# A change to a kernel

A Trainium2 kernel in raw Bass. Each change is traced through the code before it is run; then its result is given, and at the end why.

## The inputs

The reference program's inputs, by name, type and shape:

~~~text
x: float32 [3125, 128]
src: int32 [103125]
dst: int32 [103125]
edge_attr_2: float32 [103125, 2]
edge_attr_32: float32 [103125, 32]
edge_type_16: int32 [103125]
edge_type_2: int32 [103125]
edge_weight: float32 [103125]
L0_gnn_Wq: float32 [128, 128]
L0_gnn_Wk: float32 [128, 128]
L0_gnn_Wv: float32 [128, 128]
L0_gnn_rel_q: float32 [2, 128]
L0_gnn_rel_k: float32 [2, 128]
L0_gnn_rel_v: float32 [2, 128]
L0_gnn_Wt: float32 [32, 128]
L0_gnn_bt: float32 [128]
L0_gnn_Wd1: float32 [2, 64]
L0_gnn_bd1: float32 [64]
L0_gnn_Wd2: float32 [64, 8]
L0_gnn_bd2: float32 [8]
L0_gnn_decay_scale: float32 [8]
L0_gnn_c_mag: float32 []
L0_gnn_hyp_beta: float32 [8]
L0_gnn_logit_alpha: float32 [8]
L0_gnn_Wo: float32 [128, 128]
L0_gnn_bo: float32 [128]
L0_gnn_g1: float32 [128]
L0_gnn_be1: float32 [128]
L0_gnn_g2: float32 [128]
L0_gnn_be2: float32 [128]
L0_gnn_Wf1: float32 [128, 512]
L0_gnn_bf1: float32 [512]
L0_gnn_Wf2: float32 [512, 128]
L0_gnn_bf2: float32 [128]
L1_gnn_W1: float32 [128, 128]
L1_gnn_w2: float32 [128]
L2_gnn_W1: float32 [258, 128]
L2_gnn_b1: float32 [128]
L2_gnn_gamma: float32 [128]
L2_gnn_beta: float32 [128]
L2_gnn_W2: float32 [128, 128]
L2_gnn_b2: float32 [128]
L3_gnn_edge_emb_W: float32 [16, 32]
L3_gnn_msg_W: float32 [128, 160]
L3_gnn_msg_b: float32 [128]
L3_gnn_upd_W: float32 [128, 128]
L3_gnn_upd_b: float32 [128]
L3_gnn_ln_g: float32 [128]
L3_gnn_ln_b: float32 [128]
~~~

## The kernel

This version passes the check below. Parts that the changes do not touch are left out, as marked.

~~~python
from contextlib import ExitStack
import numpy as np
import concourse.bass as bass
from concourse import mybir
F32 = mybir.dt.float32
I32 = mybir.dt.int32
BF16 = mybir.dt.bfloat16
ALU = mybir.AluOpType
ACT = mybir.ActivationFunctionType
AX = mybir.AxisListType.X
P = 128
N, D = 3125, 128
# ... lines 13 to 31 left out
EW = TT * P
# ... lines 33 to 57 left out
        self.e, self.sem, self.n = e, sem, 0
# ... lines 59 to 66 left out
class Signals:
    def __init__(self, sem):
# ... lines 69 to 90 left out
        self.radius_dve = sem("radius_dve")
        self.radius_act = sem("radius_act")
        self.m_scale = sem("m_scale")
        self.lists_set = sem("lists_set")
# ... lines 95 to 154 left out
        self.types3 = sem("types3")
        self.relu3 = sem("relu3")
        self.pos_ix = sem("pos_ix")
        self.pos_counted = sem("pos_counted")
        self.pos_ends = sem("pos_ends")
        self.join_rows_pe = sem("join_rows_pe")
        self.join_rows = sem("join_rows")
        self.join_arg = sem("join_arg")
        self.join_exp = sem("join_exp")
        self.join_scan = sem("join_scan")
        self.join_rep = sem("join_rep")
        self.join_num = sem("join_num")
        self.join_back_pe = sem("join_back_pe")
        self.join_back = sem("join_back")
        self.ffn_pe = sem("ffn_pe")
        self.ffn_act = sem("ffn_act")
        self.d_x = sem("d_x")
        self.d_prep = sem("d_prep")
        self.d_weights = sem("d_weights")
        self.d_wd = sem("d_wd")
        self.d_w2 = sem("d_w2")
        self.d_frow = sem("d_frow")
        self.d_halves = sem("d_halves")
        self.d_lists = sem("d_lists")
        self.d_first = sem("d_first")
        self.d_stage = [sem(f"d_stage{s}") for s in range(NS)]
        self.d_dst = sem("d_dst")
        self.d_dec = sem("d_dec")
        self.d_rows = [sem(f"d_rows{s}") for s in range(2)]
        self.d_hl = [sem(f"d_hl{s}") for s in range(2)]
        self.d_runs = [sem(f"d_runs{s}") for s in range(2)]
        self.d_gs = [sem(f"d_src_rows{s}") for s in range(RING)]
        self.d_gd = [sem(f"d_dst_rows{s}") for s in range(RING_D)]
        self.d_win = [sem(f"d_window{s}") for s in range(RING_W)]
        self.d_hlt = [sem(f"d_hlt{s}") for s in range(2)]
        self.d_y = [sem(f"d_y{s}") for s in range(2)]
        self.d_hin = [sem(f"d_h_rows{s}") for s in range(RING)]
        self.d_acc = [sem(f"d_acc{i}") for i in range(NACC)]
        self.d_pos = sem("d_positions")
        self.d_pos_keys = [sem(f"d_position_keys{s}") for s in range(2)]
        self.d_nodeg = sem("d_node_gathers")
        self.d_carry = sem("d_carry")
        self.d_ends = sem("d_ends")
# ... lines 198 to 203 stand in the diff
        def sb(name, shape, dt=F32):
            return ctx.enter_context(nc.sbuf_tensor(name, shape, dt))
        def dram(name, shape, dt=F32):
            return nc.dram_tensor(name, shape, dt).ap()
        g = Signals(lambda name: ctx.enter_context(nc.semaphore(name)))
        bank = [ctx.enter_context(nc.psum_tensor(f"bank{i}", [P, 512], F32)) for i in range(8)]
        src0 = dram("src_table0", [NET * N, 3 * D])
        dst0 = dram("dst_table0", [NET * N, 2 * D])
        tab1 = dram("table1", [N, D + 1])
        tab2a = dram("table2a", [N, D])
        tab2b = dram("table2b", [N + NET, D])
        dst_win = dram("dst_window_table", [N + NET, 2 * D])
        tab3 = dram("table3", [N, D])
        W_Y = (D + 2 * H, D + 2, None, D)
        y_rows = {L: dram(f"y_rows{L}", [EW, W_Y[L]]) for L in (0, 1, 3)}
        c_rows = {L: dram(f"carry_rows{L}", [TT, W_Y[L]]) for L in (0, 1, 3)}
        h_rows = dram("h_rows", [EW, D])
        acc_rows = [dram(f"acc_rows{i}", [N + P, D + 1]) for i in range(NACC)]
        dst_keys = dram("dst_keys", [TC * P, P])
        dst_hl = dram("dst_hl", [3, TC * P * P], BF16)
        src_hl = dram("src_hl", [2, TC * P * P], BF16)
        dec_rows = dram("dec_rows", [NDEC, TC * P * P], BF16)
        run_rows = dram("run_rows", [2, TC * P, P])
        t16_row = dram("t16_row", [1, TC * P * P])
        ea2_rows = dram("ea2_rows", [2, TC * P * P])
        first_last = dram("first_last", [2, TC * P])
        end_pos = dram("end_pos", [NB * P + 1])
        ident = sb("ident", [P, P])
        lower = sb("lower", [P, P])
        ones = sb("ones", [P, P])
        hilo_w = sb("hilo_w", [2, P], BF16)
        win_w = sb("win_w", [3, P], BF16)
        win_node = sb("win_node", [P, NBLK])
        win_ix = sb("win_ix", [P, NBLK], I32)
        is_node = sb("is_node", [P, 1])
        all_near = sb("all_near", [1, 2], I32)
        junk = sb("junk", [P, 1])
        node_id = sb("node_id", [P, NB])
        iota16 = sb("iota16", [NT16, 1])
        rep8 = sb("rep8", [H, D])
        edge_ok = sb("edge_ok", [P, TPB])
        X = sb("X", [P, NB, D])
        Hn = sb("Hn", [P, NB, D])
        stat = sb("stat", [P, 8, NB])
# ... lines 248 to 322 left out
        parts_v = arena_b[:, 2 * TC * P:4 * TC * P].bitcast(BF16).rearrange("p (k c f) -> p k c f", k=4, c=TC)
        type_h = arena_b[:, 6 * TC * P:6 * TC * P + TC * P // 2].bitcast(BF16).rearrange("p (c f) -> p c f", c=TC)
        src_c, dst_c, src_t, dst_t = (tmp_f[:, i] for i in (4, 5, 0, 1))
        rF, rB = (tmp_f[:, i] for i in (4, 5))
        first_r, last_r = hid[0][0:1, 0:TC * P], hid[1][0:1, 0:TC * P]
        wd = tlog[0][0:1, :, :].rearrange("p k f -> p (k f)")[:, 0:3 * HID].rearrange("p (k f) -> p k f", k=3)
        w_left = tlog[0][0:1, :, :].rearrange("p k f -> p (k f)")[:, 3 * HID:6 * HID].rearrange("p (k f) -> p k f", k=3)
        w_part = tlog[1][0:1, :, :].rearrange("p k f -> p (k f)")[:, 0:9 * HID // 2].bitcast(BF16).rearrange("p (i k f) -> p i k f", i=3, k=3)
        zero_rows = Wt4[0:1, D:3 * D].rearrange("p (y d) -> p y d", y=NET)
        dec_t = [rows4[s][0:NDEC, 0:TPB * P // 2].bitcast(BF16) for s in range(2)]
        nodeh = same[0][:, :, :].rearrange("p t f -> p (t f)")[:, 0:4 * NB * H].rearrange("p (k n) -> p k n", k=4)
        hidT = [arena_a[:, s * 2048:(s + 1) * 2048].rearrange("p (c n) -> p c n", c=4) for s in range(2)]
        TB = arena_a[:, 0:NB * (D + 1)].rearrange("p (b w) -> p b w", b=NB)
        e2 = arena_b[:, 0:TC * 2 * P].rearrange("p (c f) -> p c f", c=TC)
        e2s = arena_b[:, TC * 2 * P:2 * TC * 2 * P].rearrange("p (k c f) -> p k c f", k=2, c=TC)
        ZB = -(-NB // 2)
        zeros = arena_b[:, 2 * TC * 2 * P:2 * TC * 2 * P + ZB * (D + 1)].rearrange("p (b w) -> p b w", b=ZB)
        hb_ = [ybuf[s][:, :, 0:D] for s in range(2)]
        sums, squares = bank[6][0:1, :], bank[7][0:1, :]
        bn = relb[0:1, :, :].rearrange("p y (k f) -> p (y k) f", f=D)
        gb = Wqkv[0:1, 0:2 * D].rearrange("p (k f) -> p k f", k=2)
        bnr = Wf1[:, 0:2 * D].rearrange("p (k f) -> p k f", k=2)
        AB = [v.rearrange("p (b w) -> p b w", b=NB) for v in
              [arena_a[:, j * NB * (D + 1):(j + 1) * NB * (D + 1)] for j in range(NACC - 1)] + [arena_b[:, 0:NB * (D + 1)]]]
        te, cnt, end, start, lastp = (npos[:, i, :] for i in range(5))
        pos_w = 4096
        first_pos = {True: arena_b[:, pos_w:pos_w + TT], False: first_row}
        keys_pos = {True: [arena_b[:, pos_w + TT + i * P:pos_w + TT + (i + 1) * P] for i in range(2)],
                    False: [YE_flat[:, i * P:(i + 1) * P] for i in range(2)]}
        s_ = lambda i: stat[:, i, :]
        def stage_views(s):
            return (arena_a[:, s * 1024:s * 1024 + 768].rearrange("p (y w) -> p y w", y=NET),
                    arena_a[:, s * 1024 + 768:(s + 1) * 1024])
        def rows_of(L):
            wy = W_Y[L]
            return (YE_flat[:, 0:NB * wy].rearrange("p (b w) -> p b w", b=NB),
                    CE_flat[:, 0:NB * wy].rearrange("p (b w) -> p b w", b=NB),
                    arena_b[:, 0:TC * wy].rearrange("p (c w) -> p c w", c=TC))
        join_work = arena_b[:, TC * WMAX:TC * WMAX + 5 * TT].rearrange("p (k t) -> p k t", k=5)
        def edge_rows(table, k):
            return table[k * TPB * P:(k + 1) * TPB * P, :].rearrange("(t p) w -> p t w", p=P)
        def key_slice(k):
# ... lines 365 to 370 stand in the diff
            e.dma_start(dst_view[:, 0:TC - 1, :], ap[0:c6 * w].rearrange("(c p f) -> p c f", p=P, f=P * w)).then_inc(sem, 16)
            e.dma_start(dst_view[0:rest, TC - 1, :], ap[c6 * w:FULL * P * w].rearrange("(p f) -> p f", f=P * w)).then_inc(sem, 16)
            e.dma_start(dst_view[rest:rest + 1, TC - 1, 0:TAIL * w], ap[FULL * P * w:E * w].unsqueeze(0)).then_inc(sem, 16)
        def sp_feature_rows(e, names):
            for i, n_ in enumerate(names):
                e.dma_start(frow[:, i, :], row_bc(a[n_])).then_inc(g.d_frow, 16)
        def sp_store_nodes(e, tab, view, sem):
            e.dma_start(tab[0:(NB - 1) * P, :].rearrange("(b p) w -> p b w", p=P), view[:, 0:NB - 1, :]).then_inc(sem, 16)
            e.dma_start(tab[(NB - 1) * P:N, :], view[0:NLAST, NB - 1, :]).then_inc(sem, 16)
        def sp_prologue(e):
            e.wait_ge(g.pads_set, 1)
            e.dma_start(X[:, 0:NB - 1, :], a["x"][0:(NB - 1) * P, :].rearrange("(b p) d -> p b d", p=P)).then_inc(g.d_x, 16)
            e.dma_start(X[0:NLAST, NB - 1, :], a["x"][(NB - 1) * P:N, :]).then_inc(g.d_x, 16)
            e.wait_ge(g.pads_set, 2)
            sp_load_tiled(e, g.d_prep, keys_i[:, SRC], a["src"], 1)
            sp_load_tiled(e, g.d_prep, keys_i[:, DST], a["dst"], 1)
            sp_load_tiled(e, g.d_prep, keys_i[:, TY2], a["edge_type_2"], 1)
            sp_load_tiled(e, g.d_prep, keys_i[:, TY16], a["edge_type_16"], 1)
            sp_load_tiled(e, g.d_prep, keys_f[:, WGT], a["edge_weight"], 1)
            for i, n_ in enumerate(("Wq", "Wk", "Wv")):
                e.dma_start(Wqkv[:, i * D:(i + 1) * D], a["L0_gnn_" + n_]).then_inc(g.d_weights, 16)
            for i, n_ in enumerate(("rel_q", "rel_k", "rel_v")):
                e.dma_start(relb[:, :, i * D:(i + 1) * D], row_bc(a["L0_gnn_" + n_])).then_inc(g.d_weights, 16)
            e.dma_start(btb[:, :], row_bc(a["L0_gnn_bt"])).then_inc(g.d_weights, 16)
            e.wait_ge(g.pads_set, 3)
            for i in range(4):
                e.dma_start(Wt4[i * T_DIM:(i + 1) * T_DIM, i * D:(i + 1) * D], a["L0_gnn_Wt"]).then_inc(g.d_weights, 16)
            e.dma_start(wd[:, 0, :], a["L0_gnn_Wd1"][0:1, :]).then_inc(g.d_weights, 16)
            e.dma_start(wd[:, 1, :], row_bc(a["L0_gnn_bd1"], 1)).then_inc(g.d_weights, 16)
            e.dma_start(wd[:, 2, :], a["L0_gnn_Wd1"][1:2, :]).then_inc(g.d_weights, 16)
            e.dma_start(Wd2a[0:HID, :], a["L0_gnn_Wd2"]).then_inc(g.d_weights, 16)
            e.dma_start(Wd2a[HID:HID + 1, :], row_bc(a["L0_gnn_bd2"], 1)).then_inc(g.d_weights, 16)
            e.dma_start(hrow[:, 0, :], row_bc(a["L0_gnn_decay_scale"])).then_inc(g.d_weights, 16)
            for t in range(TPB):
                e.dma_start(scale_col[t * H:(t + 1) * H, :], col(a["L0_gnn_decay_scale"])).then_inc(g.d_weights, 16)
            e.dma_start(hrow[:, 1, :], row_bc(a["L0_gnn_logit_alpha"])).then_inc(g.d_weights, 16)
            e.dma_start(hrow[:, 2, :], row_bc(a["L0_gnn_hyp_beta"])).then_inc(g.d_weights, 16)
            e.dma_start(cmag[:, 0:1], a["L0_gnn_c_mag"].unsqueeze(0).broadcast_to([P, 1])).then_inc(g.d_weights, 16)
            e.dma_start(wsq[:, 0, :], a["L0_gnn_Wo"]).then_inc(g.d_weights, 16)
            for j, table in enumerate((src_hl, dst_hl)):
                e.wait_ge(g.lists_set, j + 1)
                for i in range(2):
                    e.dma_start(table[i, :].rearrange("(c p f) -> p c f", p=P, f=P), parts_v[:, 2 * j + i]).then_inc(g.d_halves, 16)
            e.wait_ge(g.lists_set, 3)
            e.dma_start(dst_hl[2, :].rearrange("(c p f) -> p c f", p=P, f=P), type_h).then_inc(g.d_halves, 16)
            e.wait_ge(g.lists_set, 4)
# ... lines 417 to 419 left out
            e.wait_ge(g.lists_set, 5)
# ... lines 421 to 427 left out
            e.wait_ge(g.lists_set, 6)
# ... lines 429 to 471 left out
        def sp_store_sums(e, L, k, layers):
            s = k % 2
            e.wait_ge(g.sums_out, 4 * (layers * NBLK + k + 1))
            e.dma_start(edge_rows(y_rows[L], k), ybuf[s][:, :, 0:W_Y[L]]).then_inc(g.d_y[s], 16)
# ... lines 476 to 555 left out
        def sp_join(e, L, j, phase, layers):
# ... lines 557 to 560 left out
            lasts = y_rows[L].rearrange("(t e) w -> t e w", e=P)[:, P - 1, :]
# ... lines 562 to 598 left out
        def sp_l2_store_h(e, k):
            s = k % 2
            e.wait_ge(g.addend_used, 2 * (NBLK + k + 1))
            e.dma_start(edge_rows(h_rows, k), hb_[s]).then_inc(g.d_y[s], 16)
# ... lines 603 to 626 left out
        def sp_l2_h_in(e, k):
            r = k % RING
            if k >= RING:
                e.wait_ge(g.relu2, k - RING + 1)
            e.dma_start(GS[r][:, :, 0:D], edge_rows(h_rows, k)).then_inc(g.d_hin[r], 16)
        def sp_l2_sums(e):
            for s in range(2):
                e.wait_ge(g.d_y[s], lane_base(s, 2, 3, 16))
            e.wait_ge(g.dve_through, 4)
            for n in range(NBLK):
                for j in (0, 1) if n == 0 else (n + 1,):
                    if j < NBLK:
                        sp_load_keys(e, j, src_hl, 2)
                for j in (0, 1, 2) if n == 0 else (n + 2,):
                    if j < NBLK:
                        sp_l2_h_in(e, j)
            e.wait_ge(g.pe_through, 4)
            e.wait_ge(g.act_through, 4)
            e.wait_ge(g.dve_through, 5)
            for j in range(NACC):
                e.wait_ge(g.d_acc[j], 32 * NBLK)
            for j in range(NACC):
                e.dma_start(AB[j], acc_rows[j][0:NB * P, :].rearrange("(b p) w -> p b w", p=P)).then_inc(g.d_hin[j], 16)
        def sp_l3(e):
            e.wait_ge(g.nodes_ready, 8)
            sp_feature_rows(e, ("L3_gnn_msg_b", "L3_gnn_upd_b", "L3_gnn_ln_g", "L3_gnn_ln_b"))
            e.wait_ge(g.proj_used, 49)
            sp_store_nodes(e, tab3, S1, g.d_tab)
            for n in range(NBLK + 2):
                for j in (0, 1) if n == 0 else (n + 1,):
                    if j < NBLK:
                        if j >= 2:
                            e.wait_ge(g.addend_pe, 2 * (2 * NBLK + j - 1))
                        e.dma_start(rows4[j % 2][:, :], t16_row[:, key_slice(j)].broadcast_to([NT16, TPB * P])).then_inc(g.d_rows[j % 2], 16)
                if 0 <= n - 1 < NBLK:
                    sp_load_keys(e, n - 1, dst_hl, 3)
                if n >= 2:
                    sp_store_sums(e, 3, n - 2, 3)
        def sync(e):
            sp_prologue(e)
            e.wait_ge(g.windows_ready, 1)
            sp_wait_tables0(e)
            flag = e.value_load(all_near[0:1, 0:1], min_val=0, max_val=1)
            with e.If(flag != 0):
                sp_l0_windows(e)
# ... lines 672 to 677 stand in the diff
            flag = e.value_load(all_near[0:1, 0:1], min_val=0, max_val=1)
            with e.If(flag != 0):
                sp_l2_windows(e)
            with e.If(flag != 1):
                sp_l2_any(e)
            e.dma_start(gb[:, 0, :], a["L2_gnn_gamma"].unsqueeze(0)).then_inc(g.d_w2, 16)
            e.dma_start(gb[:, 1, :], a["L2_gnn_beta"].unsqueeze(0)).then_inc(g.d_w2, 16)
            sp_l2_sums(e)
            sp_l3(e)
            sp_join(e, 3, 2, 6, 4)
            e.wait_ge(g.nodes_ready, 10)
            sp_store_nodes(e, out, X, g.d_out)
            e.wait_ge(g.d_out, 32)
        def pool_constants(e):
            own = Chain(e, g.pool_own)
            e.wait_ge(g.consts_set, 1)
            e.affine_select(out=ident[:, :], in_=ident[:, :], compare_op=ALU.not_equal, fill=1.0,
                            base=0, pattern=[[-1, P]], channel_multiplier=1)
            e.affine_select(out=lower[:, :], in_=lower[:, :], compare_op=ALU.is_gt, fill=0.0,
                            base=0, pattern=[[-1, P]], channel_multiplier=1)
            e.affine_select(out=hilo_w[:, :], in_=hilo_w[:, :], compare_op=ALU.is_gt, fill=64.0,
                            base=0, pattern=[[0, P]], channel_multiplier=1)
            e.affine_select(out=is_node[:, :], in_=is_node[:, :], compare_op=ALU.is_ge, fill=0.0,
                            base=WIN - 1, pattern=[[0, 1]], channel_multiplier=-1)
            e.affine_select(out=win_w[:, WIN:P], in_=win_w[:, WIN:P], compare_op=ALU.is_ge, fill=0.0,
                            base=-2, pattern=[[0, NET]], channel_multiplier=1)
            own.step(e.affine_select(out=win_w[:, 0:WIN], in_=win_w[:, 0:WIN], compare_op=ALU.is_ge, fill=0.0,
                                     base=1, pattern=[[0, WIN]], channel_multiplier=-1))
            e.affine_select(out=win_w[:, 0:WIN], in_=win_w[:, 0:WIN], compare_op=ALU.is_gt, fill=64.0,
                            base=0, pattern=[[0, WIN]], channel_multiplier=1)
            own.step(e.affine_select(out=rep8[:, :], in_=rep8[:, :], compare_op=ALU.is_ge, fill=0.0,
                                     base=0, pattern=[[1, D]], channel_multiplier=-DH))
            e.affine_select(out=rep8[:, :], in_=rep8[:, :], compare_op=ALU.is_ge, fill=0.0,
                            base=DH - 1, pattern=[[-1, D]], channel_multiplier=DH)
            e.affine_select(out=edge_ok[:, :], in_=edge_ok[:, :], compare_op=ALU.is_ge, fill=0.0,
                            base=E - 1 - (NBLK - 1) * TPB * P, pattern=[[-P, TPB]], channel_multiplier=-1)
            e.iota(junk[:, :], [[0, 1]], base=N, channel_multiplier=1, allow_small_or_imprecise_dtypes=True)
            e.iota(node_id[:, :], [[P, NB]], base=0, channel_multiplier=1, allow_small_or_imprecise_dtypes=True)
            e.iota(iota16[:, :], [[0, 1]], base=0, channel_multiplier=1, allow_small_or_imprecise_dtypes=True).then_inc(g.consts_ready, 1)
        def pool_gather(e, out_, table, idx, sem):
            e.indirect_dma_start(out_, None, table, bass.IndirectOffsetOnAxis(ap=idx, axis=0)).then_inc(sem, 16)
        def pool_gather_block(e, ring, w, k, table, ix, sems):
            r = k % len(ring)
# ... lines 721 to 759 left out
        def pool_join(e, L, j, phase, layers):
# ... lines 761 to 764 left out
            for b in range(NB):
                pool_gather(e, YE[:, b, :], y_rows[L], end_ix[:, b:b + 1], g.d_nodeg)
# ... lines 767 to 773 left out
                    e.wait_ge(g.gs_used, NBLK + n - RING + 1)
                    e.wait_ge(g.logits_ready, NBLK + n - RING + 1)
                pool_gather_block(e, GS, D + 1, n, tab1, src_ix, g.d_gs)
        def pool_l2_windows(e):
            for n in range(NBLK):
                pool_window(e, n, tab2b, D, 1)
                if n >= RING:
                    e.wait_ge(g.addend_used, 2 * (NBLK + n - RING + 1))
                pool_gather_block(e, GS, D, n, tab2a, src_ix, g.d_gs)
        def pool_l2_any(e):
            for n in range(NBLK):
                if n >= RING:
                    e.wait_ge(g.addend_used, 2 * (NBLK + n - RING + 1))
                pool_gather_block(e, GS, D, n, tab2a, src_ix, g.d_gs)
                if n >= RING_D:
                    e.wait_ge(g.gd_used, NBLK + n - RING_D + 1)
                pool_gather_block(e, GD, D, n, tab2b, dst_ix, g.d_gd)
        def pool_l2_add(e, k):
            s = k % 2
            e.wait_ge(g.targets2, k + 1)
            e.wait_ge(g.sums_out, 4 * (2 * NBLK + k + 1))
            for t in range(TPB):
                j = t % NACC
                added = 2 * k + t // NACC
                if added:
                    e.wait_ge(g.d_acc[j], 16 * added)
                e.indirect_dma_start(acc_rows[j], bass.IndirectOffsetOnAxis(ap=add_ix[k % RING_IX][:, t:t + 1], axis=0),
                                     ybuf[s][:, t, 0:D + 1], None, compute_op=ALU.add).then_inc(g.d_acc[j], 16)
        def pool_l3(e):
            e.wait_ge(g.d_tab, 128)
            for n in range(NBLK):
                if n >= RING:
                    e.wait_ge(g.relu3, n - RING + 1)
                pool_gather_block(e, GS, D, n, tab3, src_ix, g.d_gs)
        def gpsimd(e):
            pool_constants(e)
            sp_wait_tables0(e)
            e.wait_ge(g.cols_act, 6)
            e.wait_ge(g.cols_dve, 6)
            e.wait_ge(g.windows_ready, 1)
            flag = e.value_load(all_near[0:1, 0:1], min_val=0, max_val=1)
            with e.If(flag != 0):
                pool_l0_windows(e)
# ... lines 817 to 822 stand in the diff
            e.wait_ge(g.d_zero, 224)
            flag = e.value_load(all_near[0:1, 0:1], min_val=0, max_val=1)
            with e.If(flag != 0):
                pool_l2_windows(e)
            with e.If(flag != 1):
                pool_l2_any(e)
            for k in range(NBLK):
                pool_l2_add(e, k)
            pool_l3(e)
            pool_join(e, 3, 2, 6, 4)
        def act_norm(e, u, src_v, dst_v, scratch, relu):
            mu, var, neg, shift = (stat[:, i, :] for i in (0, 1, 6, 7))
            e.wait_ge(g.norm_mean, u + 1)
            for b in range(NH_):
                sq = e.activation(scratch[:, b, :], src_v[:, b, :], ACT.Square, bias=neg[:, b:b + 1], accum_out=var[:, b:b + 1])
            sq.then_inc(g.norm_squares, 1)
            e.wait_ge(g.norm_var, u + 1)
            e.activation(var, var, ACT.Sqrt).then_inc(g.norm_std, 1)
            e.wait_ge(g.norm_shift, u + 1)
            for b in range(NH_):
                low = e.activation(dst_v[:, b, :], src_v[:, b, :], ACT.Relu if relu else ACT.Identity,
                                   bias=shift[:, b:b + 1], scale=var[:, b:b + 1])
            low.then_inc(g.norm_low, 1)
        def act_transposed(e, u, dst_):
            for q in range(0, NG, 2):
                w_ = len(group(q)) * P
                e.wait_ge(g.tr_pe, NG * u + q + 1)
                e.activation(dst_[:, 4 * q * P:4 * q * P + w_], bank[4][:, 0:w_], ACT.Copy).then_inc(g.tr_act, 1)
        def act_prologue(e):
            act_norm(e, 0, X[:, :, :], Hn[:, :, :], S2, True)
            act_transposed(e, 0, HT)
            e.wait_ge(g.norm_done, 1)
            e.activation(S2, Hn[:, :, :], ACT.Square).then_inc(g.radius_act, 1)
            e.wait_ge(g.radius_dve, 1)
            e.activation(cmag[:, 2:3], cmag[:, 1:2], ACT.Sqrt).then_inc(g.radius_act, 1)
            e.wait_ge(g.radius_dve, 2)
            e.activation(s_(2), s_(2), ACT.Sqrt).then_inc(g.radius_act, 1)
            e.wait_ge(g.radius_dve, 3)
            e.activation(s_(4), s_(3), ACT.Tanh).then_inc(g.radius_act, 1)
            for i, outs_ in enumerate((src_col, dst_col, src_ix, dst_ix, src_tix, dst_tix)):
                bk = (2 * i + 1) % 4
                w_ = (TC - 4) * P
                e.wait_ge(g.cols_pe, 2 * i + 2)
                e.activation(outs_[:, 4 * P:4 * P + w_], bank[bk][:, 0:w_], ACT.Copy).then_inc(g.cols_act, 1)
            e.wait_ge(g.d_weights, 464)
            e.activation(hrow[:, 3, :], hrow[:, 1, :], ACT.Exp, scale=-1.0).then_inc(g.radius_act, 1)
            e.wait_ge(g.m_scale, 1)
            e.wait_ge(g.d_lists, 288)
            for b in range(NB):
# ... lines 872 to 875 left out
                for y in range(NET):
                    e.activation(stage_s[:, y, 2 * D:3 * D], Hn[:, b, :], ACT.Identity, scale=stat[:, 4, b:b + 1])
                e.activation(stage_w[:, D:2 * D], Hn[:, b, :], ACT.Identity, scale=stat[:, 4, b:b + 1]).then_inc(g.stage_act, 1)
        def act_sums(e, k, w, pair, layers, stored):
# ... lines 880 to 884 left out
            e.activation(ybuf[s][:, 2 * pair:2 * pair + 2, 0:w], bank[bk][:, 0:2 * w].rearrange("p (t f) -> p t f", t=2), ACT.Copy).then_inc(g.sums_out, 1)
# ... lines 886 to 897 left out
        def act_l0_windows(e):
            e.wait_ge(g.d_dec, 192)
            for n in range(NBLK + 3):
# ... lines 901 to 904 left out
                if b0:
# ... lines 906 to 908 left out
                    e.activation(eat[s0][:, :, :], bank[3][:, 0:2 * P].rearrange("p (h f) -> p h f", h=2), ACT.Copy).then_inc(g.eat_ready, 1)
# ... lines 910 to 925 left out
                if b2:
# ... lines 927 to 930 left out
                    e.activation(msg[s2][:, :, D:D + H], v3(bank[6][:, 2 * P:2 * P + R]), ACT.Copy).then_inc(g.exp_ready, 1)
                    e.activation(ybuf[s2][:, :, D + H:D + 2 * H], v3(bank[6][:, P:P + R]), ACT.Copy).then_inc(g.max_copied, 1)
# ... lines 933 to 946 left out
        def act_exponentials(e, k, nh, layers):
# ... lines 948 to 951 left out
            e.activation(ybuf[s][:, :, D + nh:D + 2 * nh], bank[6][:, 128:128 + R].rearrange("p (t h) -> p t h", t=TPB), ACT.Copy).then_inc(g.max_copied, 1)
# ... lines 953 to 955 left out
        def act_l0_any(e):
            for n in range(NBLK + 3):
# ... lines 958 to 960 left out
                if b0:
# ... lines 962 to 964 left out
                    e.activation(eat[s0][:, :, :], bank[4][:, 0:2 * P].rearrange("p (h f) -> p h f", h=2), ACT.Copy).then_inc(g.eat_ready, 1)
# ... lines 966 to 1030 left out
        def act_layer2_head(e):
            act_norm(e, 4, X[:, :, :], Hn[:, :, :], S2, True)
            act_transposed(e, 4, HT)
            for q in range(NG):
                bs = group(q)
                e.wait_ge(g.proj_pe, 4 * NG + q + 1)
                e.activation(S2[:, bs[0]:bs[-1] + 1, :], bank[q % 2][:, 0:len(bs) * P].rearrange("p (b f) -> p b f", b=len(bs)), ACT.Copy).then_inc(g.proj_used, 1)
# ... lines 1038 to 1040 left out
                e.wait_ge(g.addend_used, 2 * (NBLK + k + 1))
                if k >= 2:
                    e.wait_ge(g.stats2_pe, k - 1)
                e.activation(msg[s][:, :, 0:D], hb_[s], ACT.Square).then_inc(g.squares2, 1)
        def act_l2_sums(e):
            e.wait_ge(g.bn_dve, 1)
            e.activation(bn[:, 2, :], bn[:, 2, :], ACT.Sqrt).then_inc(g.bn_act, 1)
            e.wait_ge(g.dve_through, 4)
            for n in range(NBLK + 1):
                if n < NBLK:
                    s = n % 2
                    e.wait_ge(g.scaled2, n + 1)
                    if n >= 2:
                        e.wait_ge(g.sums_pe, 4 * (2 * NBLK + n - 1))
                    e.activation(msg[s][:, :, 0:D], GS[n % RING][:, :, 0:D], ACT.Relu).then_inc(g.relu2, 1)
                if n >= 1:
                    k = n - 1
                    added = tuple((g.d_acc[j], 32 * (k - 1)) for j in range(NACC)) if k >= 2 else ()
                    for pair in range(TPB // 2):
                        act_sums(e, k, D + 1, pair, 2, added)
        def act_l3(e):
            act_transposed(e, 5, HT)
            act_norm(e, 5, X[:, :, :], Hn[:, :, :], S2, True)
            act_transposed(e, 6, HT)
            for n in range(NBLK + 2):
                if 0 <= n - 1 < NBLK:
                    k = n - 1
                    s = k % 2
                    e.wait_ge(g.addend_used, 2 * (2 * NBLK + k + 1))
                    if k >= 2:
                        e.wait_ge(g.sums_pe, 4 * (3 * NBLK + k - 1))
                    e.activation(msg[s][:, :, 0:D], GS[k % RING][:, :, 0:D], ACT.Relu).then_inc(g.relu3, 1)
                if n >= 2:
                    for pair in range(TPB // 2):
                        act_sums(e, n - 2, D, pair, 3, y_stored(n - 2, 3))
        def scalar(e):
            act_prologue(e)
            e.wait_ge(g.windows_ready, 1)
            e.wait_ge(g.l0_prep, 1)
            flag = e.value_load(all_near[0:1, 0:1], min_val=0, max_val=1)
            with e.If(flag != 0):
                act_l0_windows(e)
            with e.If(flag != 1):
# ... lines 1084 to 1089 stand in the diff
            act_join_exp(e, 1, 1)
            act_layer2_head(e)
            flag = e.value_load(all_near[0:1, 0:1], min_val=0, max_val=1)
            with e.If(flag != 0):
                act_l2_squares(e)
            with e.If(flag != 1):
                act_l2_squares(e)
            e.drain().then_inc(g.act_through, 1)
            act_l2_sums(e)
            e.drain().then_inc(g.act_through, 1)
            act_l3(e)
            e.drain().then_inc(g.act_through, 1)
            act_transposed(e, 7, HT)
            act_norm(e, 6, Hn[:, :, :], Hn[:, :, :], S2, False)
        NH_ = NB // 2
        def dve_norm(e, own, u, src_v, dst_v, scratch, relu):
            mu, var, neg, shift = (stat[:, i, :] for i in (0, 1, 6, 7))
            own.step(e.tensor_reduce(mu, src_v, AX, ALU.add))
            e.tensor_scalar(neg, mu, -1.0 / D, None, ALU.mult).then_inc(g.norm_mean, 1)
            e.wait_ge(g.norm_mean, u + 1)
            rest = scratch[:, NH_:NB, :]
            own.step(e.tensor_tensor(rest, src_v[:, NH_:NB, :], bc(neg[:, NH_:NB], 2, D), ALU.add))
            own.step(e.tensor_tensor(rest, rest, rest, ALU.mult))
            own.step(e.tensor_reduce(var[:, NH_:NB], rest, AX, ALU.add))
            e.wait_ge(g.norm_squares, u + 1)
            own.step(e.tensor_scalar(var, var, 1.0 / D, EPS, ALU.mult, ALU.add))
            e.reciprocal(var, var).then_inc(g.norm_var, 1)
            e.wait_ge(g.norm_std, u + 1)
            e.tensor_tensor(shift, neg, var, ALU.mult).then_inc(g.norm_shift, 1)
            e.wait_ge(g.norm_shift, u + 1)
            for b in range(NH_, NB):
                own.mark(e.tensor_scalar(dst_v[:, b, :], src_v[:, b, :], var[:, b:b + 1], shift[:, b:b + 1], ALU.mult, ALU.add))
            own.settle()
            if relu:
                own.step(e.tensor_scalar(dst_v[:, NH_:NB, :], dst_v[:, NH_:NB, :], 0.0, None, ALU.max))
            e.wait_ge(g.norm_low, u + 1)
            e.tensor_copy(stat[:, 5, 0:1], stat[:, 6, 0:1]).then_inc(g.norm_done, 1)
            e.wait_ge(g.norm_done, u + 1)
        def dve_transposed(e, u, dst_):
            for i, q in enumerate(range(1, NG, 2)):
                w_ = len(group(q)) * P
                e.wait_ge(g.tr_pe, NG * u + q + 1)
                e.tensor_copy(dst_[:, 4 * q * P:4 * q * P + w_], bank[5][:, 0:w_]).then_inc(g.tr_dve, 1)
# ... lines 1133 to 1141 left out
        def dve_prologue(e, own):
# ... lines 1143 to 1159 left out
            e.wait_ge(g.radius_act, 1)
# ... lines 1161 to 1163 left out
            e.tensor_scalar(cmag[:, 1:2], cmag[:, 1:2], 1e-15, None, ALU.max).then_inc(g.radius_dve, 1)
            e.wait_ge(g.radius_act, 2)
            own.step(e.reciprocal(cmag[:, 3:4], cmag[:, 2:3]))
            own.step(e.tensor_scalar(cmag[:, 3:4], cmag[:, 3:4], 1.0 - 1e-5, None, ALU.mult))
            e.tensor_reduce(s_(2), S2, AX, ALU.add).then_inc(g.radius_dve, 1)
            e.wait_ge(g.radius_act, 3)
            own.step(e.tensor_scalar(s_(2), s_(2), 1e-15, None, ALU.max))
            e.tensor_scalar(s_(3), s_(2), cmag[:, 2:3], None, ALU.mult).then_inc(g.radius_dve, 1)
            e.wait_ge(g.radius_dve, 3)
            own.step(e.reciprocal(s_(5), s_(3)))
            e.wait_ge(g.radius_act, 4)
# ... lines 1175 to 1190 left out
            for j, key in enumerate((SRC, DST)):
# ... lines 1192 to 1194 left out
                e.tensor_copy(parts_v[:, 2 * j + 1], lo_i[:, 0]).then_inc(g.lists_set, 1)
                e.wait_ge(g.lists_set, j + 1)
            e.tensor_copy(type_h, keys_f[:, TY2]).then_inc(g.lists_set, 1)
# ... lines 1198 to 1219 left out
            e.tensor_scalar(parts_v[:, 3], keys_f[:, TY2], 0.0, None, ALU.is_equal).then_inc(g.lists_set, 1)
# ... lines 1221 to 1225 left out
            e.tensor_copy(w_part[:, 2], w_left).then_inc(g.lists_set, 1)
# ... lines 1227 to 1231 left out
            e.tensor_scalar(rB, rB, BIG, -BIG, ALU.mult, ALU.add).then_inc(g.lists_set, 1)
            e.wait_ge(g.radius_act, 5)
# ... lines 1234 to 1501 left out
        def dve_softmax_rows(e, own, L, nh, u):
# ... lines 1503 to 1509 left out
            own.step(e.tensor_scalar(stat[:, 0, :], has_carry, BIG, -BIG, ALU.mult, ALU.add))
            own.step(e.tensor_tensor(mC, mC, bc(stat[:, 0, :], 2, nh), ALU.add))
# ... lines 1512 to 1552 left out
        def dve_layer1_head(e, own):
# ... lines 1554 to 1559 left out
            own.step(e.tensor_reduce(stat[:, 0, :], S1, AX, ALU.add))
            e.tensor_copy(TB[:, :, D], stat[:, 0, :])
# ... lines 1562 to 1630 left out
        def dve_l2_sums(e, own):
# ... lines 1632 to 1651 left out
            e.drain().then_inc(g.dve_through, 1)
# ... lines 1653 to 1675 left out
        def dve_layer2_tail(e, own):
            cnts, rc, share = stat[:, 2, :], stat[:, 3, :], stat[:, 4, :]
# ... lines 1678 to 1719 left out
                        g_ = GS[r][:, 4 * hf:4 * hf + 4, 0:D]
                        e.wait_ge(g.addend_pe, 2 * (2 * NBLK + k) + hf + 1)
                        e.tensor_tensor(g_, g_, bank[hf][:, :].rearrange("p (t f) -> p t f", t=4), ALU.add).then_inc(g.addend_used, 1)
                if n < NBLK:
                    s = n % 2
                    e.wait_ge(g.d_rows[s], rows_base(s, 2) + 16 * turns(n, 2))
                    e.tensor_scalar(rows4[s][:, :], rows4[s][:, :], iota16[:, 0:1], None, ALU.is_equal).then_inc(g.types3, 1)
                if n >= 2:
                    for hf in range(2):
                        dve_same_half(e, n - 2, hf, dst_col, 3)
        def rows_base(s, layers):
            return lane_base(s, 2, 1, 48) + (16 if s == (NBLK - 1) % 2 else 0) + lane_base(s, 2, layers - 1, 16)
        def dve_layer3_tail(e, own):
            YE, CE, _ = rows_of(3)
            dve_join(e, own, 3, 0, 2)
            own.step(e.tensor_tensor(CE, CE, bc(has_carry, 2, D), ALU.mult))
            own.step(e.tensor_tensor(YE, YE, CE, ALU.add))
            own.step(e.tensor_scalar(stat[:, 0, :], degree, 1.0, None, ALU.max))
            own.step(e.reciprocal(stat[:, 0, :], stat[:, 0, :]))
            own.step(e.tensor_tensor(stat[:, 0, :], stat[:, 0, :], valid, ALU.mult))
            e.tensor_tensor(S1, YE, bc(stat[:, 0, :], 2, D), ALU.mult).then_inc(g.nodes_ready, 1)
            dve_transposed(e, 7, HT)
            for q in range(NG):
                sl, ps, nb = dve_group_view(q)
                e.wait_ge(g.proj_pe, 7 * NG + q + 1)
                e.tensor_tensor(S1[:, sl, :], ps, bc(frow[:, 1, :], 1, nb), ALU.add).then_inc(g.proj_used, 1)
            e.wait_ge(g.proj_used, 8 * NG)
            own.step(e.tensor_tensor(Hn[:, :, :], Hn[:, :, :], S1, ALU.add))
            dve_norm(e, own, 6, Hn[:, :, :], Hn[:, :, :], S2, False)
            own.step(dve_affine(e, own, Hn[:, :, :], frow[:, 2, :], frow[:, 3, :]))
            e.tensor_tensor(X[:, :, :], X[:, :, :], Hn[:, :, :], ALU.add).then_inc(g.nodes_ready, 1)
        def vector(e):
            own = Chain(e, g.dve_own)
            dve_prologue(e, own)
            e.wait_ge(g.l0_prep, 1)
            sp_wait_tables0(e)
            e.wait_ge(g.windows_ready, 1)
            flag = e.value_load(all_near[0:1, 0:1], min_val=0, max_val=1)
            with e.If(flag != 0):
                dve_l0_windows(e, Chain(e, g.dve_own_l0))
            with e.If(flag != 1):
                dve_l0_any(e, Chain(e, g.dve_own_l0))
            e.drain().then_inc(g.dve_through, 1)
# ... lines 1763 to 1768 stand in the diff
            e.wait_ge(g.dve_through, 2)
            dve_layer2_head(e, own)
            flag = e.value_load(all_near[0:1, 0:1], min_val=0, max_val=1)
            with e.If(flag != 0):
                dve_l2_windows(e)
            with e.If(flag != 1):
                dve_l2_any(e)
            e.drain().then_inc(g.dve_through, 1)
            e.wait_ge(g.dve_through, 3)
            dve_l2_sums(e, own)
            e.drain().then_inc(g.dve_through, 1)
            e.wait_ge(g.dve_through, 5)
            dve_layer2_tail(e, own)
            dve_layer3_head(e, own)
            dve_l3(e)
            e.drain().then_inc(g.dve_through, 1)
            e.wait_ge(g.dve_through, 6)
            dve_layer3_tail(e, own)
        def pe_transposed(e, u, src_v):
            for q in range(NG):
                bk = 4 + q % 2
                if q % 2 and (q >= 2 or u):
                    e.wait_ge(g.tr_dve, 3 * u + q // 2)
                if q % 2 == 0 and (q >= 2 or u):
                    e.wait_ge(g.tr_act, 4 * u + q // 2)
                for b in group(q):
                    turned = e.transpose(bank[bk][:, (b % 4) * P:(b % 4 + 1) * P], src_v[:, b, :], ident[:, :])
                turned.then_inc(g.tr_pe, 1)
        def pe_all_transposed(e, u):
            e.wait_ge(g.tr_act, 4 * (u + 1))
            e.wait_ge(g.tr_dve, 3 * (u + 1))
        def pe_turn_weight(e, u, src_, parts=P, width=P):
            if u:
                e.wait_ge(g.trw_dve, u)
            e.transpose(bank[6][0:width, 0:parts], src_, ident[0:parts, 0:parts]).then_inc(g.trw_pe, 1)
        def pe_project(e, u, weight):
            for q in range(NG):
                if q or u:
                    e.wait_ge(g.proj_used, NG * u + max(q - 1, 0))
                for b in group(q):
                    made = e.matmul(bank[q % 2][:, (b % 4) * P:(b % 4 + 1) * P], HT[:, b * P:(b + 1) * P], weight, start=True, stop=True)
                made.then_inc(g.proj_pe, 1)
# ... lines 1811 to 2132 left out
            pe_turn_weight(e, 1, wtmp[:, D:D + T_DIM], width=T_DIM)
            pe_turn_weight(e, 2, emb[:, :], parts=NT16, width=T_DIM)
            pe_turn_weight(e, 3, wtmp[:, 0:D])
            pe_turn_weight(e, 4, wsq[:, 5, :])
            e.wait_ge(g.trw_dve, 5)
            e.matmul(bank[6][0:NT16, 0:D], embT[:, :], We3[:, :], start=True, stop=True).then_inc(g.trw_pe, 1)
            pe_all_transposed(e, 6)
            pe_project(e, 6, wsq[:, 3, :])
        def pe_l3(e):
            e.wait_ge(g.trw_dve, 6)
            e.wait_ge(g.proj_used, 7 * NG)
            for n in range(NBLK + 2):
                if n < NBLK:
                    s = n % 2
                    e.wait_ge(g.types3, n + 1)
                    for hf in range(2):
                        if n:
                            e.wait_ge(g.addend_used, 2 * (2 * NBLK + n - 1) + hf + 1)
                        for t in range(4):
                            tt = 4 * hf + t
                            row = e.matmul(bank[hf][:, t * P:(t + 1) * P], rows4[s][:, tt * P:(tt + 1) * P], Em[:, :], start=True, stop=True)
                        row.then_inc(g.addend_pe, 1)
                if n >= 2:
                    for hf in range(2):
                        pe_same_half(e, n - 2, hf, 3)
                    e.wait_ge(g.relu3, n - 1)
                    for pair in range(TPB // 2):
                        pe_sums(e, n - 2, D, pair, 3)
        def pe_layer3_tail(e):
            pe_join(e, 3, 0, 2, 6)
            e.wait_ge(g.nodes_ready, 9)
            pe_transposed(e, 7, S1)
            pe_all_transposed(e, 7)
            pe_project(e, 7, wsq[:, 4, :])
        def tensor(e):
            pe_prologue(e)
            e.wait_ge(g.windows_ready, 1)
            e.wait_ge(g.d_wd, 192)
            flag = e.value_load(all_near[0:1, 0:1], min_val=0, max_val=1)
            with e.If(flag != 0):
                pe_l0_windows(e)
            with e.If(flag != 1):
# ... lines 2175 to 2180 stand in the diff
            pe_join(e, 1, 1, 1, 2)
            pe_layer2_head(e)
            flag = e.value_load(all_near[0:1, 0:1], min_val=0, max_val=1)
            with e.If(flag != 0):
                pe_l2_windows(e)
            with e.If(flag != 1):
                pe_l2_any(e)
            e.drain().then_inc(g.pe_through, 1)
            pe_l2_sums(e)
            e.drain().then_inc(g.pe_through, 1)
            pe_layer2_tail(e)
            pe_layer3_head(e)
            pe_l3(e)
            e.drain().then_inc(g.pe_through, 1)
            pe_layer3_tail(e)
        block = ctx.enter_context(nc.Block())
        block.sync(sync)
        block.gpsimd(gpsimd)
        block.scalar(scalar)
        block.vector(vector)
        block.tensor(tensor)
def kernel(**inputs):
    import concourse.bacc as bacc
    from concourse.bass_utils import run_bass_kernel_spmd
    nc = bacc.Bacc("TRN2", target_bir_lowering=False, num_devices=1)
    arrays, aps = {}, {}
    for name, value in inputs.items():
        v = np.ascontiguousarray(value).reshape(np.shape(value) or (1,))
        arrays[name] = v
        aps[name] = nc.dram_tensor(name, v.shape, mybir.dt.from_np(v.dtype), kind="ExternalInput").ap()
    out = nc.dram_tensor("out", (N, D), F32, kind="ExternalOutput").ap()
    program(nc, aps, out)
    r = run_bass_kernel_spmd(nc, [arrays], core_ids=[0])
    return r.results[0]["out"]
~~~

## The check

Each version is built for the chip and then run in the instruction-level simulator with its race detector on. The run must end, and the outputs must be finite and agree with the reference within bounds. A version can fail by a data race, a semaphore race, a deadlock, NaN or inf, wrong values, a read of memory that it has not written, or a refusal by the build. The simulator fills memory that was never written with NaN and refuses most reads of bytes that still belong to an earlier tile.

## Change 1, to the kernel above

~~~diff
--- before.py
+++ after.py
@@ -198,6 +198,8 @@
         self.d_zero = sem("d_zero")
         self.d_tab = sem("d_tab")
         self.d_out = sem("d_out")
+        self.phase_ended = sem("phase_ended")
+        self.phase_begun = sem("phase_begun")
 def program(nc, a, out):
     ctx = ExitStack()
     with ctx:
@@ -365,6 +367,9 @@
             return slice(k * TPB * P, (k + 1) * TPB * P)
         def lane_base(slot, ring, layers, each):
             return layers * turns_a_layer(slot, ring) * each
+        def others_pause(e):
+            e.drain().then_inc(g.phase_ended, 1)
+            e.wait_ge(g.phase_begun, 1)
         def sp_load_tiled(e, sem, dst_view, ap, w):
             c6 = (TC - 1) * P * P
             rest = FULL - (TC - 1) * P
@@ -672,6 +677,13 @@
             with e.If(flag != 1):
                 sp_l0_any(e)
             sp_join(e, 0, 0, 1, 1)
+            e.wait_ge(g.phase_ended, 4)
+            for s_m in (g.radius_dve, g.radius_act, g.lists_set):
+                e.sem_clear(s_m)
+            e.drain().then_inc(g.phase_begun, 1)
+            e.wait_ge(g.radius_act, 1)
+            e.dma_start(h_rows[0:64,:], h_rows[128:192,:]).then_inc(g.lists_set, 16)
+            e.wait_ge(g.lists_set, 16)
             sp_l1(e)
             sp_join(e, 1, 1, 2, 2)
             sp_l2(e)
@@ -817,6 +829,7 @@
             with e.If(flag != 1):
                 pool_l0_any(e)
             pool_join(e, 0, 0, 1, 1)
+            others_pause(e)
             pool_l1(e)
             pool_join(e, 1, 1, 2, 2)
             e.wait_ge(g.d_tab, 96)
@@ -1084,6 +1097,8 @@
                 act_l0_any(e)
             e.drain().then_inc(g.act_through, 1)
             act_layer0_tail(e)
+            others_pause(e)
+            e.activation(stat[:,2,:], stat[:,3,:],ACT.Copy).then_inc(g.radius_act, 1)
             act_layer1_head(e)
             act_l1(e)
             e.drain().then_inc(g.act_through, 1)
@@ -1763,6 +1778,7 @@
             e.wait_ge(g.dve_through, 1)
             e.wait_ge(g.act_through, 1)
             dve_layer0_tail(e, own)
+            others_pause(e)
             dve_layer1_head(e, own)
             dve_l1(e, own)
             e.drain().then_inc(g.dve_through, 1)
@@ -2175,6 +2191,7 @@
                 pe_l0_any(e)
             e.drain().then_inc(g.pe_through, 1)
             pe_layer0_tail(e)
+            others_pause(e)
             pe_layer1_head(e)
             pe_l1(e)
             e.drain().then_inc(g.pe_through, 1)
~~~

### Trace

1. The diff, hunk by hunk.
 - `Signals`: two new semaphores, `phase_ended` and `phase_begun`.
 - `others_pause(e)`: a drain that adds 1 to `phase_ended`, then a wait for `phase_begun >= 1`.
 - `sync`, between `sp_join(e, 0, 0, 1, 1)` and `sp_l1(e)`: wait `phase_ended >= 4`, clear `radius_dve`, `radius_act` and `lists_set`, drain with +1 on `phase_begun`, wait `radius_act >= 1`, DMA from `h_rows[128:192,:]` to `h_rows[0:64,:]` with +16 on `lists_set`, wait `lists_set >= 16`.
 - `gpsimd`: a pause between `pool_join(e, 0, 0, 1, 1)` and `pool_l1`.
 - `scalar`: a pause after `act_layer0_tail`, then `e.activation(stat[:,2,:], stat[:,3,:],ACT.Copy)` with +1 on `radius_act`.
 - `vector`: a pause after `dve_layer0_tail`.
 - `tensor`: a pause after `pe_layer0_tail`.

2. Count of the rendezvous. `others_pause` is called once each by Pool, ACT, DVE and PE, outside every `e.If`. `phase_ended` goes 0, 1, 2, 3, 4, and `e.wait_ge(g.phase_ended, 4)` needs all four. `phase_begun` goes 0 to 1 once, and four engines wait for 1. No wait can be met early, since 4 is the total.

3. Does each increment of `phase_ended` mean that the engine's earlier work is complete? The Trainium skill's PSUM page says that an increment on a trailing nop is no completion signal, but that one on a drain is, because drain waits for the engine to go idle. All four increments sit on `e.drain()`. The compute increments of `radius_dve`, `radius_act` and `lists_set` issued before the pause have therefore landed when SP passes 4.

4. Can a clear meet an old wait? Printed waits on `radius_dve` are in `act_prologue` (1, 2, 3) and `dve_prologue` (3). Printed waits on `radius_act` are in `dve_prologue` (1, 2, 3, 4, 5). Printed waits on `lists_set` are in `sp_prologue` (1 to 6) and `dve_prologue` (`j + 1`). ACT and DVE have passed theirs before their drains, and SP has passed its own in program order. The other printed layers name none of the three. Left-out lines could, and nothing is guessed about them.

5. Can a new increment come before a clear? ACT's copy with `.then_inc(g.radius_act, 1)` stands behind its wait for `phase_begun >= 1`. That increment comes from SP's drain, which follows the three `sem_clear` lines on the same sequencer. So the order is clear, `phase_begun`, ACT copy, `radius_act` 0 to 1, SP wait met. Without the clear the old value, at least 5, would satisfy that wait; with it, only the new increment does.

6. Does SP deadlock on `radius_act >= 1`? ACT needs only `phase_begun`, which SP has already raised, and its copy depends on nothing else. SP goes on. The remaining cycle would be a layer 0 tail on ACT, DVE or PE that needs a load issued in `sp_l1`, now held behind the pause. The bodies of `sp_l1`, `sp_join` and the three layer 0 tails are left out, so that edge cannot be formed. Pool pauses after its own join gathers, and SP has issued its join by then.

7. The ACT operand. `stat` is `[P, 8, NB]` in SBUF, and both slices are `[128, NB]` fp32, legal for an ACT Copy. Who writes `stat[:,3,:]` first? `e.tensor_scalar(s_(3), s_(2), cmag[:, 2:3], None, ALU.mult)` in `dve_prologue`, so the source is written, ordered by DVE's drain through `phase_ended` and `phase_begun`.

8. Does the ACT write to `stat[:,2,:]` race with DVE after the pause? DVE goes into `dve_layer1_head` at the same time. Its printed lines touch `stat[:, 0, :]`, and `dve_norm` touches indices 0, 1, 6, 7 and 5. None is 2 or 3. The next printed use of 2 and 3 is in `dve_layer2_tail` (`cnts, rc`), after `dve_through` 5; before that, `dve_norm` for unit 4 waits on `norm_squares`, and ACT has drained with `act_through` by then. The left-out lines of `dve_layer1_head` and `dve_softmax_rows` may use index 2 or 3; that remains open, without a printed conflict.

9. The DMA's semaphore. `lists_set` is 0 after the clear and DVE no longer adds to it in any printed line. The DMA engine page of the Trainium skill asks for a semaphore at 0 at first DMA use and waits at multiples of 16. Here it goes from 0 to 16 with one DMA in flight, and the wait is 16. That rule's advice to dedicate one semaphore is bent, since compute increments used it before, yet none is in flight. No semaphore race follows.

10. The DMA's memory. `h_rows = dram("h_rows", [EW, D])` with EW = TT * P. Both 64-row slices lie inside it if EW is at least 192, which an N of 3125 nodes and many edge blocks make certain. Source rows 128 to 191 and destination rows 0 to 63 do not overlap. The DMA is DRAM to DRAM with no cast, legal on SP.

11. Who writes `h_rows[128:192,:]` before this read? `h_rows` is created by `nc.dram_tensor(name, shape, dt)` with no input kind, so it has no initial content. The only printed writer is `sp_l2_store_h`: `e.dma_start(edge_rows(h_rows, k), hb_[s])`, behind `e.wait_ge(g.addend_used, 2 * (NBLK + k + 1))`, in layer 2. For k = 0 it covers rows 0 to TPB * P - 1, which includes 128 to 191, but it is issued in layer 2, after `sp_l1` and the second join. The new read stands before `sp_l1`. The only printed reader is `sp_l2_h_in`, later still.

12. Could an earlier left-out line write it? The name belongs to layer 2's h values, and layers 0 and 1 store to `y_rows[L]` and `c_rows[L]`. The printed evidence gives no writer before layer 2. So 64 * 128 fp32 values are read that nothing has written, and the simulator holds NaN there.

13. Does the NaN spread? The destination rows 0 to 63 are written again by `sp_l2_store_h` for k = 0 before `sp_l2_h_in` loads them. SP passed `lists_set >= 16` long before, so that second write is ordered too. The final output would stay right; the fault is the read itself, which the check counts as a failure.

14. Other engines after the pause. PE, Pool and DVE run on into unchanged code. Their waits use semaphores that are not cleared, so their counts stand.

15. Weighing. The rendezvous, the clears and the reuse of `radius_act` and `lists_set` are ordered by steps 3, 5 and 9. The open points (a layer 0 tail that needs `sp_l1`, a hidden use of `stat` 2 or 3) rest on unseen lines. The fault on every schedule is the DMA that reads `h_rows[128:192,:]` before any printed write. The forecast is a failure by a read of unwritten memory, met at that DMA; the doubt is whether a plain DRAM-to-DRAM copy of such bytes, later overwritten, is refused.

Verdict before the run: it reads memory that it has not written, or goes out of bounds (chance of passing: 36 in 100).

### Result

The version produced NaN or inf.

~~~text
NonfiniteError: h_rows has 8192 nan elements, 100%
~~~

## Trying a fix

Step 11, with step 12, found this fault: the 8192 nan elements of `h_rows` are the 64 × 128 values of source `h_rows[128:192,:]`. A repair can supply a written source of that shape; `a["x"][128:192, :]` is an input, complete before any engine starts.

~~~diff
--- before.py
+++ after.py
@@ -683,5 +683,5 @@
             e.drain().then_inc(g.phase_begun, 1)
             e.wait_ge(g.radius_act, 1)
-            e.dma_start(h_rows[0:64,:], h_rows[128:192,:]).then_inc(g.lists_set, 16)
+            e.dma_start(h_rows[0:64,:], a["x"][128:192, :]).then_inc(g.lists_set, 16)
             e.wait_ge(g.lists_set, 16)
             sp_l1(e)
~~~

The input `x` holds finite fp32 rows of width D, so the DMA no longer reads unwritten bytes, and its destination, count of 16 and wait stay as they were. No new writer appears. The remaining risk is a fault the first one hid, such as a use of `stat[:,2,:]` or of a cleared semaphore in left-out lines. No printed line shows one, so a pass is the likelier result. Chance of passing: 82 in 100.

The patched version passed the check.

The run confirms that the check accepts the copy from `a["x"][128:192, :]`, with the pauses and clears kept; the patched version was not run on a chip. The patch cures the read and adds no order. It gives up the move within `h_rows`, since input rows now reach rows 0 to 63. A first DMA into `h_rows[128:192,:]`, with a wait for it, would have kept that. The pauses and clears were not tested alone.

## Why change 1 failed

The check's own text decides the case: the simulator fills memory that was never written with NaN, and a read of memory that the version has not written is a failure. The message names `h_rows`, the source of the copy, and not `out`. Before the change, the order inside layer 2 protected these rows. SP stores the blocks through `sp_l2_store_h`, whose calls are left out, and waits for `d_y` in `sp_l2_sums` before `sp_l2_h_in` loads any of them.

A chip would likely not be harmed (not run). The copy would move stale DRAM bytes into rows 0 to 63. SP waits for `lists_set` 16 before going on, and the k = 0 store replaces those rows before the printed reader loads them. The patch therefore likely changes no result on a chip.

The trace in hindsight. The forecast was right about the cause, a copy of unwritten `h_rows`. The check reported it as NaN values, not as a refused read. Steps 11 and 12 decided it and hold. The result settles the doubt in step 15 about whether a plain DRAM-to-DRAM copy, later overwritten, is caught.

Step 10 takes the bounds as certain from `N` and "many edge blocks", which do not fix the unprinted `TT`. The bounds themselves hold: the message counts all 8192 values of the source slice. Step 12 describes the layer 0 and 1 stores partly from left-out lines. Steps 6 and 8 left doubts on unseen bodies; the patched version keeps the pauses and the `stat` copy and passed, which closes them for the simulator only.

To carry over. When a change adds a copy between scratch DRAM rows, find a write of the source rows that is ordered to land before the copy reads them; an unwritten source fails this check even if the destination is overwritten before use.
